# A change to a kernel

A Trainium2 kernel in raw Bass. Each change is traced through the code before it is run; then its result is given, and at the end why.

## The inputs

The reference program's inputs, by name, type and shape:

~~~text
x: float32 [625, 1024]
src: int32 [20000]
dst: int32 [20000]
edge_type_2: int32 [20000]
edge_type_8: int32 [20000]
L0_gnn_ln_weight: float32 [1024]
L0_gnn_W_rel: float32 [2, 1024, 286]
L0_gnn_W_root: float32 [1024, 286]
L0_gnn_conv_bias: float32 [286]
L0_gnn_wo_weight: float32 [286, 1024]
L1_gnn_weight: float32 [8, 1024, 1024]
L1_gnn_root: float32 [1024, 1024]
L1_gnn_bias: float32 [1024]
L1_gnn_w_gate: float32 [2048, 1024]
L1_gnn_b_gate: float32 [1024]
~~~

## The kernel

This version passes the check below. Parts that the changes do not touch are left out, as marked.

~~~python
from contextlib import ExitStack
import concourse.bass as bass
from concourse import mybir
ALU = mybir.AluOpType
ACT = mybir.ActivationFunctionType
AX = mybir.AxisListType
F32 = mybir.dt.float32
F16 = mybir.dt.float16
I32 = mybir.dt.int32
RMAX = bass.bass_isa.ReduceOp.max
P = 128
NODES, D = 625, 1024
NT = -(-NODES // P)
NPAD = NT * P
TAIL = NODES - (NT - 1) * P
DC = D // P
HALF = D // 2
# ... lines 18 to 20 left out
R0, R1 = 2, 8
# ... lines 22 to 28 left out
WCOLS = WIN * (R0 + R1)
# ... lines 30 to 40 left out
X_GAIN = 2.0 ** 9
PROD_GAIN = 2.0 ** -17
EPS_RMS, EPS_LN = 1e-6, 1e-5
U_W0, U_WO, U_ROOT, U_REL = 0, 1, 2, 4
F3 = (1 + R0) * F
FH = F3 // 2
U_GX = U_REL + 2 * R1
U_GU = U_GX + 2
UNITS = U_GU + 2
def build(nc, x_d, src_d, dst_d, t2_d, t8_d, lnw_d, wrel_d, wroot_d, cb_d, wo_d,
          w1_d, root_d, b1_d, wg_d, bg_d, out_d):
    with ExitStack() as ctx:
        def sb(name, shape, dt):
            return ctx.enter_context(nc.sbuf_tensor(name, shape, dt))
        def ps(name, shape, dt):
            return ctx.enter_context(nc.psum_tensor(name, shape, dt))
        def sem(name):
            return ctx.enter_context(nc.semaphore(name))
        x = sb("x", [P, NT, D], F32)
        u_mem = sb("u_mem", [P, NT * D], F32)
        xT = sb("xT", [P, 2, DC, NPAD], F16)
        stage = sb("stage", [P, 2, DC * HALF], F32)
        wsplit = sb("wsplit", [P, 2, 2, DC * HALF], F16)
        p_mem = sb("p_mem", [P, 2 * NT * HALF], F32)
        c_mem = sb("c_mem", [P, R1 * NT * NPAD], F16)
        vec = sb("vec", [P, D], F32)
        convb = sb("convb", [P, F], F32)
        ident = sb("ident", [P, P], F32)
        iota_src = sb("iota_src", [P, NPAD], F16)
        iota_win = sb("iota_win", [P, WCOLS], F16)
        win_base = sb("win_base", [P, NWIN], F32)
        keyT = sb("keyT", [EC, CH, 3], F32)
        ones = sb("ones", [P, 1], F16)
        eps = sb("eps", [P, 3], F32)
# ... lines 75 to 81 stand in the diff
        am = sb("am", [P, 2], F32)
        ar = sb("ar", [P, 2], F32)
        lnmax = sb("lnmax", [P, 1], F32)
        rowmax = sb("rowmax", [P, 2, NT], F32)
        ss = sb("ss", [P, NT], F32)
        std = sb("std", [P, 3, NT], F32)
        rstd = sb("rstd", [P, 3, NT], F32)
        stats = sb("stats", [P, 2, NT, 2, 6], F32)
        mv = sb("mv", [P, 2, NT, 2], F32)
        coef0 = sb("coef0", [P, R0, NT], F32)
        coef = sb("coef", [P, NT], F32)
        cy = sb("cy", [P, NT], F32)
        cz = sb("cz", [P, 2, NT], F32)
        ci = sb("ci", [P, 4], F32)
        shift = sb("shift", [P, NT], F32)
        u = u_mem[:, :].rearrange("p (t d) -> p t d", t=NT)
        w_cnt = R0 * NT * NPAD // 2
        cnt2 = u_mem[:, 0:w_cnt].bitcast(F16).rearrange("p (r s n) -> p r s n", r=R0, s=NT)
        acc0 = u_mem[:, w_cnt:w_cnt + NT * FPAD].rearrange("p (t f) -> p t f", t=NT)
        cnt8 = c_mem[:, :].rearrange("p (r s n) -> p r s n", r=R1, s=NT)
        us = c_mem[:, 0:2 * NT * D].bitcast(F32).rearrange("p (t d) -> p t d", t=NT)
        uT = c_mem[:, 2 * NT * D:4 * NT * D].rearrange("p (a c n) -> p a c n", a=2, c=DC)
        gate_land = c_mem[:, 4 * NT * D:4 * NT * D + DC * HALF]
# ... lines 105 to 112 left out
        w_q = NT * R0 * F // 2
        q_part = [st_mem[:, a * w_q:(a + 1) * w_q].bitcast(F16).rearrange("p (s f) -> p s f", s=NT) for a in range(2)]
        root_stage = xT[:, :, :, :].rearrange("p a c n -> p (a c n)")[:, 0:2 * DC * HALF].bitcast(F32)
        wo_at = 2 * DC * HALF - FC * D
# ... lines 117 to 121 left out
        w_p = NT * HALF
        p_part = [[p_mem[:, s * w_p + a * w_p // 2:s * w_p + (a + 1) * w_p // 2].bitcast(F16).rearrange(
            "p (t f) -> p t f", t=NT) for a in range(2)] for s in range(2)]
        zx = [p_mem[:, s * w_p:(s + 1) * w_p].rearrange("p (t f) -> p t f", t=NT) for s in range(2)]
# ... lines 126 to 131 left out
        sc_f, rows_f, lnsc_f = sc[:, :, :].bitcast(F32), rows[:, :, :, :].bitcast(F32), lnsc[:, :].bitcast(F32)
        psP = ps("psP", [P, NT, 512], F32)
        psA = ps("psA", [P, 2, 512], F32)
        psC = ps("psC", [P, 512], F32)
# ... lines 136 to 151 left out
        keyT_ready = sem("keyT_ready")
        bounds_ready = sem("bounds_ready")
        bounds_max = sem("bounds_max")
        table_ready = sem("table_ready")
        onehot_free = sem("onehot_free")
        onehot_ready = sem("onehot_ready")
        chunk_ready = sem("chunk_ready")
        win_counted = sem("win_counted")
        counts_padded = sem("counts_padded")
# ... lines 161 to 167 stand in the diff
        turned = sem("turned")
        turned_hi = sem("turned_hi")
        turned_split = sem("turned_split")
        wsum_ready = sem("wsum_ready")
        max_ready = sem("max_ready")
        scale_step = sem("scale_step")
        whi_ready = sem("whi_ready")
        wlo_ready = sem("wlo_ready")
        w_used = sem("w_used")
# ... lines 177 to 197 left out
        p_full = sem("p_full")
        p_hi = sem("p_hi")
        p_done = sem("p_done")
        coef_ready = sem("coef_ready")
# ... lines 202 to 204 left out
        us_ready = sem("us_ready")
        tanh_ready = sem("tanh_ready")
        z_full = sem("z_full")
        z_done = sem("z_done")
        out_ready = sem("out_ready")
        out_stored = sem("out_stored")
        block = ctx.enter_context(nc.Block())
        def unit_weights(i, slot):
            st, hi, lo = flat_weights(i, slot)
            c = FC if i == U_WO else DC
            return [v.rearrange("p (c f) -> p c f", c=c) for v in (st, hi, lo)]
        def flat_weights(i, slot):
            n = DC * F3 if i == U_W0 else FC * D if i == U_WO else DC * HALF
            if i == U_W0:
                return st_mem[:, 0:n], sp_mem[:, 0:n], sp_mem[:, n:2 * n]
            st = st_mem[:, wo_at:wo_at + n] if i == U_WO else root_stage if i == U_ROOT else stage[:, slot, :]
            return st, wsplit[:, slot, 0, 0:n], wsplit[:, slot, 1, 0:n]
        def scale_col(i, slot):
            return i if i <= U_WO else 2 + slot
        def blocks_of(t):
            k = AHEAD
            for n in BLOCKS:
                yield [(t * sum(BLOCKS) + (k + m), (k + m) % 2) for m in range(n)]
                k += n
        def by_twos(engine, j0, j1, window):
            if j1 - j0 > 3:
                with engine.Fori(0, (j1 - j0) // 2) as it:
                    for b in range(2):
                        window(2 * it + (j0 + b), (j0 + b) % 2)
# ... lines 234 to 239 stand in the diff
        @block.sync
        def _(sp):
            for a, v in enumerate((src_d, dst_d, t8_d, t2_d)):
                sp.dma_start(edges[:, a, :, :], v.rearrange("(h p e) -> p h e", p=CP, e=EC)).then_inc(edges_loaded, 16)
            sp.dma_start(x[:, 0:NT - 1, :], x_d[0:(NT - 1) * P, :].rearrange("(t p) d -> p t d", p=P)).then_inc(x_loaded, 16)
            sp.wait_ge(x_padded, 1)
            sp.dma_start(x[0:TAIL, NT - 1, :], x_d[(NT - 1) * P:NODES, :]).then_inc(x_loaded, 16)
            sp.dma_start(vec[:, :], lnw_d.partition_broadcast(P)).then_inc(lnw_loaded, 16)
            def by_chunk(v):
# ... lines 249 to 255 left out
            def load(i, slot, src):
                sp.wait_ge(wlo_ready, i - 1)
                sp.dma_start(unit_weights(REL, slot)[0], src).then_inc(stage_full[slot], 16)
            sp.wait_ge(wlo_ready, 1)
            sp.wait_ge(wo_padded, 1)
            st_wo = unit_weights(U_WO, 1)[0]
            sp.dma_start(st_wo[:, 0:FC - 1, :], by_chunk(wo_d[0:(FC - 1) * P, :])).then_inc(stage_full[1], 16)
            sp.dma_start(st_wo[0:F - (FC - 1) * P, FC - 1, :], wo_d[(FC - 1) * P:F, :]).then_inc(wo_tail_loaded, 16)
            sp.wait_ge(w_used, 1)
            sp.dma_start(unit_weights(U_ROOT, 0)[0], by_chunk(root_d[:, 0:HALF])).then_inc(stage_full[0], 16)
            load(U_ROOT + 1, 1, by_chunk(root_d[:, HALF:D]))
            sp.wait_ge(agg0_full, NT * R0)
            w1_v = w1_d.rearrange("r (c p) f -> p (r c) f", p=P)
            with sp.Fori(0, R1) as r:
                for h in range(2):
                    load(U_REL + 2 * r + h, h, w1_v[:, bass.ts(r, DC), h * HALF:(h + 1) * HALF])
            sp.wait_ge(p_done, 2 * NT)
            sp.dma_start(vec[:, :], bg_d.partition_broadcast(P)).then_inc(gate_bias_loaded, 16)
            for k, top in ((U_GX, D), (U_GU, 0)):
                for h in range(2):
                    load(k + h, h, by_chunk(wg_d[top:top + D, h * HALF:(h + 1) * HALF]))
            for t in range(NT):
                n = P if t < NT - 1 else TAIL
                sp.wait_ge(out_ready, t + 1)
# ... lines 280 to 282 left out
        def _(pool):
# ... lines 284 to 295 left out
            nc.gpsimd.iota(iota_win[:, 0:WIN * R1].rearrange("p (w r) -> p w r", r=R1), pattern=[[16, WIN], [1, R1]],
                           base=0, **loose).then_inc(consts_ready, 1)
            nc.gpsimd.iota(iota_win[:, WIN * R1:WCOLS].rearrange("p (w r) -> p w r", r=R0), pattern=[[16, WIN], [1, R0]],
# ... lines 299 to 304 left out
            nc.gpsimd.memset(cnt8[:, :, :, NPAD - WPAD:NPAD], 0.0).then_inc(counts_padded, 1)
# ... lines 306 to 309 left out
            def unit_max(i, slot):
                pool.wait_ge(wsum_ready, i + 1)
                pool.sem_inc(pool_turns, 1)
# ... lines 313 to 315 left out
            nc.gpsimd.memset(unit_weights(U_WO, 1)[0][:, FC - 1, :], 0.0).then_inc(wo_padded, 1)
            unit_max(U_WO, 1)
# ... lines 318 to 321 left out
        def _(act):
# ... lines 323 to 325 left out
            act.wait_ge(sumsq_ready, NT)
            act.wait_ge(consts_ready, 12)
            nc.scalar.activation(std[:, 0, :], ss[:, :], ACT.Sqrt, bias=eps[:, 0:1], scale=1.0 / D).then_inc(rms_std_ready, 1)
            def split_hi(k, t, dst, gain):
                if k == 1:
                    act.wait_ge(wlo_ready, U_ROOT + 1)
                for g in range(2):
                    n = 2 * NT * k + 2 * t + g
                    act.wait_ge(turned, n + 1)
# ... lines 335 to 359 stand in the diff
            def copy_window(j, b):
                for bank, s0, s1 in ((2 * b, 0, 3), (2 * b + 1, 3, NT)):
                    w = psP[:, bank, 0:(s1 - s0) * WCOLS].rearrange("p (s k) -> p s k", k=WCOLS)
                    w8 = w[:, :, 0:WIN * R1].rearrange("p s (w r) -> p s r w", r=R1)
                    w2 = w[:, :, WIN * R1:WCOLS].rearrange("p s (w r) -> p s r w", r=R0)
                    o8 = cnt8[:, :, s0:s1, bass.ts(j, WIN)].rearrange("p r s w -> p s r w")
                    o2 = cnt2[:, :, s0:s1, bass.ts(j, WIN)].rearrange("p r s w -> p s r w")
                    nc.scalar.activation(o8, w8, ACT.Copy)
                    last = nc.scalar.activation(o2, w2, ACT.Copy)
# ... lines 369 to 381 left out
            def q_high(t, h):
                act.wait_ge(q_full, 2 * t + h + 1)
                src, cols = ((psA[:, 0, F:FH], slice(0, FH - F)), (psA[:, 1, 0:FH], slice(FH - F, F3 - F)))[h]
                nc.scalar.activation(q_part[0][:, t, cols], src, ACT.Copy, scale=PROD_GAIN).then_inc(q_hi, 1)
            split_hi(0, 0, xT, 1.0)
            copy_windows(0, 1)
            split_hi(0, 1, xT, 1.0)
            split_hi(0, 2, xT, 1.0)
            copy_windows(1, 2)
            split_hi(0, 3, xT, 1.0)
            split_hi(0, 4, xT, 1.0)
            weight_sum(U_W0, 0, 48)
            copy_windows(2, 4)
            weight_hi(U_W0, 0)
# ... lines 396 to 405 left out
            def copy_tiles(copy):
# ... lines 407 to 409 left out
                weight_sum(U_WO, 1, slot_load(U_WO))
# ... lines 411 to 415 left out
            weight_hi(U_WO, 1)
            def elu_exponential(t):
                act.wait_ge(agg0_done, R0 * t + R0)
# ... lines 419 to 427 left out
            weight_sum(U_ROOT, 0, slot_load(U_ROOT))
# ... lines 429 to 431 left out
            weight_hi(U_ROOT, 0)
            y_high(4)
            def ln_deviation(k, t):
                act.wait_ge(ln_var[k], t + 1)
                nc.scalar.activation(std[:, 1 + k, t:t + 1], mv[:, k, t, 1:2], ACT.Sqrt, bias=eps[:, 1:2]).then_inc(ln_std[k], 1)
            def x1_apply(t):
                act.wait_ge(ln_factors, 2 * t + 2)
                nc.scalar.activation(x[:, t, :], x[:, t, :], ACT.Identity, bias=shift[:, t:t + 1],
                                     scale=rstd[:, 1, t:t + 1]).then_inc(x1_ready, 1)
# ... lines 441 to 448 stand in the diff
                for t in tiles:
                    act.wait_ge(p_full, NT * (i - U_ROOT) + t + 1)
# ... lines 451 to 458 stand in the diff
                weight_sum(i + 1, 1 - slot, loads, REL)
                p_high(i, slot, range(0, 2), first)
                weight_hi(i + 1, 1 - slot, shape_of=REL)
                p_high(i, slot, range(2, NT), first)
            rel_step(U_REL, 0, slot_load(U_REL + 1), first=True)
            rel_step(U_REL + 1, 1, slot_load(U_REL + 2), first=True)
            rel_step(U_REL + 2, 0, slot_load(U_REL + 3))
            with act.Fori(0, R1 - 2) as k:
                for s in range(2):
                    rel_step(U_REL + 3 + 2 * k + s, 1 - s, slot_load(U_REL + 4 + s) + 16 * k)
            rel_step(U_GX - 1, 1, slot_load(U_GX))
            weight_sum(U_GX + 1, 1, slot_load(U_GX + 1))
            weight_hi(U_GX + 1, 1)
            weight_sum(U_GU, 0, slot_load(U_GU))
# ... lines 473 to 486 stand in the diff
                ln_deviation(1, t)
        @block.tensor
        def _(pe):
            pe.wait_ge(consts_ready, 1)
            pe.wait_ge(keys_ready, 5)
            for a in range(3):
                for h in range(2):
                    last = nc.tensor.transpose(psC[0:EC, (2 * a + h) * CP:(2 * a + h + 1) * CP], ekey[:, a, h, :], ident[0:CP, 0:CP])
            last.then_inc(keys_turned, 1)
            def turn(k, t, src, ready):
                pe.wait_ge(ready, t + 1)
                for g in range(2):
                    n = 2 * NT * k + 2 * t + g
                    if n >= 2:
                        pe.wait_ge(turned_split, n - 1)
                    for c in range(4):
                        last = nc.tensor.transpose(psA[:, g, c * P:(c + 1) * P],
                                                   src[:, t, (4 * g + c) * P:(4 * g + c + 1) * P], ident[:, :])
                    last.then_inc(turned, 1)
            pe.wait_ge(table_ready, 1)
            most_chunks = pe.value_load(most[0:1, 0:1], min_val=1, max_val=CH)
            def count_chunk(b, src, win, first):
                for s in range(NT):
                    col = (s % 3) * WCOLS
                    last = nc.tensor.matmul(psP[:, 2 * b + s // 3, col:col + WCOLS], src[:, s * P:(s + 1) * P], win,
                                            start=(first and s % 3 == 0), stop=False, skip_group_check=True)
                return last
            def count_pair(b, slot, first):
                count_chunk(b, ring_src[:, slot, 0, :], ring_win[:, slot, 0, :], first)
# ... lines 516 to 536 left out
            def product(out, lhs, i, slot, t, cols, part=None):
                _, hi, lo = unit_weights(i, slot)
                chunks = FC if i == U_WO else DC
                for c in part or range(chunks):
                    for a, w, first in ((0, hi, c == 0), (0, lo, False), (1, hi, False)):
                        last = nc.tensor.matmul(out, lhs[:, a, c, bass.ts(t, P)], w[:, c, cols],
                                                start=first, stop=(c == chunks - 1 and a == 1))
                return last
            def weights_ready(i):
                pe.wait_ge(whi_ready, i + 1)
                pe.wait_ge(wlo_ready, i + 1)
            def count_tile(t, count):
                for n, windows in enumerate(blocks_of(t)):
# ... lines 550 to 554 left out
                    if n == 0:
                        weights_ready(U_W0)
                        pe.wait_ge(turned_split, 2 * NT)
                    last = product(psA[:, h, 0:FH], xT, U_W0, 0, t, slice(h * FH, (h + 1) * FH),
# ... lines 559 to 561 left out
            turn(0, 0, xs, xs_ready)
            count_windows(0, 1)
            turn(0, 1, xs, xs_ready)
            turn(0, 2, xs, xs_ready)
            count_windows(1, 2)
            turn(0, 3, xs, xs_ready)
            turn(0, 4, xs, xs_ready)
            count_windows(2, AHEAD)
            with pe.If(most_chunks <= MEET):
                with pe.Fori(0, NT) as t:
                    count_tile(t, count_few)
            with pe.Else():
                with pe.Fori(0, NT) as t:
                    count_tile(t, count_any)
            degrees = psC[:, 0:(R1 + R0) * NT].rearrange("p (r t) -> p r t", t=NT)
            def degree(r, counts):
                for t in range(NT):
                    for s in range(NT):
# ... lines 580 to 585 stand in the diff
            for r in range(R0):
                last = degree(R1 + r, cnt2[:, r, :, :])
            last.then_inc(deg0_full, 1)
            pe.wait_ge(q_full, 2 * NT)
            pe.sem_inc(w_used, 1)
            pe.wait_ge(q_done, 3 * NT + 3)
            def aggregate0(t):
                for r in range(R0):
                    n = R0 * t + r
                    if n >= 3:
                        pe.wait_ge(agg0_done, n - 2)
                    for s in range(NT):
                        for a in range(2):
                            last = nc.tensor.matmul(psP[:, 2 + n % 3, 0:F], cnt2[:, r, s, t * P:(t + 1) * P],
# ... lines 600 to 609 left out
            def wo_product(t):
                if t == 0:
                    weights_ready(U_WO)
                else:
                    pe.wait_ge(agg0_done, NT * R0)
                pe.wait_ge(y_hi, t + 1)
                pe.wait_ge(y_lo, t + 1)
                for n in range(2 * t, 2 * t + 2):
                    if n >= NT:
                        pe.wait_ge(wo_added, n - NT + 1)
                    product(psP[:, n % NT, :], yT, U_WO, 1, t, slice(n % 2 * HALF, (n % 2 + 1) * HALF)).then_inc(wo_full, 1)
            def tile_product(i, slot, t, first=False):
# ... lines 622 to 630 stand in the diff
                pe.wait_ge(wo_added, NT + t + 1)
                pe.wait_ge(turned_split, 2 * NT + 2 * t + 2)
                tile_product(U_ROOT, 0, t, first=True)
            for t in range(NT - 1):
                aggregate0(t)
# ... lines 636 to 641 stand in the diff
            wo_product(1)
            turn_y(4)
            wo_product(2)
            pe.wait_ge(y_lo, NT)
            turn(1, 0, x, x1_ready)
            wo_product(3)
            wo_product(4)
# ... lines 649 to 665 stand in the diff
                    if not (first and t < 2):
                        pe.wait_ge(agg_done, NT * j + t - 1)
                    for s in range(NT):
                        for a in range(2):
# ... lines 670 to 714 stand in the diff
            def step(ins):
                steps[0] += 1
                ins.then_inc(dve_steps, 1)
                dve.wait_ge(dve_steps, steps[0])
            ts, stt, tt = nc.vector.tensor_scalar, nc.vector.scalar_tensor_tensor, nc.vector.tensor_tensor
            def exponents(dst, bits, least=EXP_LEAST):
                return (lambda: ts(dst[0], bits, EXP_MASK, None, ALU.bitwise_and),
                        lambda: ts(dst[1], dst[0], float(least * EXP_ONE), None, ALU.max),
                        lambda: ts(dst[2], dst[1], -1.0, float((254 + TOP) * EXP_ONE), ALU.mult, ALU.add),
                        lambda: ts(dst[3], dst[1], float(TOP * EXP_ONE), None, ALU.subtract))
# ... lines 725 to 735 left out
            stt(ekey[:, 1, :, :], edges[:, 1, :, :], 16.0, edges[:, 2, :, :], ALU.mult, ALU.add).then_inc(keys_ready, 1)
            stt(ekey[:, 2, :, :], edges[:, 1, :, :], 16.0, edges[:, 3, :, :], ALU.mult, ALU.add).then_inc(keys_ready, 1)
# ... lines 738 to 740 left out
            step(ts(ctmp[:, 4, :], ctmp[:, 2, :], 16.0, 16.0 * (WIN - 1), ALU.mult, ALU.subtract))
            step(ts(ctmp[:, 5, :], ctmp[:, 3, :], 16.0, None, ALU.mult))
            dve.wait_ge(consts_ready, 12)
            base = win_base[0:CP, :]
            for h in range(2):
                step(ts(wtmp[:, h, :], base, ctmp[:, 5, h:h + 1], None, ALU.is_le))
                step(stt(wtmp[:, 2 + h, :], base, ctmp[:, 4, h:h + 1], wtmp[:, h, :], ALU.is_ge, ALU.mult))
                step(ts(wtmp[:, 4 + h, :], wtmp[:, 2 + h, :], ctmp[:, 0, h:h + 1], None, ALU.mult))
                step(ts(wtmp[:, 6 + h, :], wtmp[:, 2 + h, :], ctmp[:, 1, h:h + 1], None, ALU.mult))
# ... lines 750 to 752 left out
            nc.vector.tensor_copy(keyT[:, :, :].rearrange("p k a -> p a k"),
                                  psC[0:EC, 0:3 * CH].rearrange("p (a k) -> p a k", a=3)).then_inc(keyT_ready, 1)
# ... lines 755 to 757 left out
            step(ts(row(12), row(10), -1.0, 200.0, ALU.mult, ALU.add))
            step(tt(row(13), row(11), row(12), ALU.subtract))
            pairs_i = wtmp[0:1, 14, :].bitcast(I32)
            step(ts(pairs_i, row(13), 0.5, 0.25, ALU.mult, ALU.add))
            step(ts(row(15), pairs_i, float(PAIRS), None, ALU.max))
            step(ts(row(16), row(15), -2.0, float(CH), ALU.mult, ALU.add))
            step(nc.vector.tensor_tensor_scan(row(17), row(22), row(15), 0.0, ALU.mult, ALU.add))
# ... lines 765 to 768 left out
            step(ts(table[:, :, 4], row(12), float(CH - MEET), None, ALU.min))
# ... lines 770 to 773 left out
            step(ts(vec[:, :], vec[:, :], lnsc_f[:, 2:3], LN_GAIN, ALU.mult, ALU.mult))
            def split_lo(k, t, dst, gain):
                for g in range(2):
                    n = 2 * NT * k + 2 * t + g
                    dve.wait_ge(turned_hi, n + 1)
                    hi = dst[:, 0, 4 * g:4 * g + 4, t * P:(t + 1) * P]
                    lo = dst[:, 1, 4 * g:4 * g + 4, t * P:(t + 1) * P]
                    stt(lo, psA[:, g, :].rearrange("p (c n) -> p c n", c=4), gain, hi,
                        ALU.mult, ALU.subtract).then_inc(turned_split, 1)
            def unit_scale(i, slot, shape_of=None):
                j = shape_of if shape_of is not None else i
                c = scale_col(j, slot)
                dve.wait_ge(max_ready, i + 1)
                for k, f in enumerate(exponents([sc[:, c, a:a + 1] for a in range(4)], ar[:, slot:slot + 1].bitcast(I32))):
                    if k in (1, 2):
                        dve.wait_ge(scale_step, 4 * i + k)
                    f().then_inc(scale_step, 1)
            def unit_lo(i, slot, shape_of=None):
                j = shape_of if shape_of is not None else i
                st, hi, lo = flat_weights(j, slot)
                dve.wait_ge(whi_ready, i + 1)
                stt(lo, st, sc_f[:, scale_col(j, slot), 2:3], hi, ALU.mult, ALU.subtract).then_inc(wlo_ready, 1)
            dve.sem_inc(onehot_free, RING)
            dve.sem_inc(win_counted, 2)
            dve.sem_inc(win_free, 2)
            dve.sem_inc(q_done, 3)
# ... lines 800 to 802 left out
            win8 = iota_win[0:EC, 0:WIN * R1]
            win2 = iota_win[0:EC, WIN * R1:WCOLS]
            def onehot_few(j, b):
                chunk = dve.value_load(table[0:1, j, 4:5], min_val=0, max_val=CH - MEET)
                wb = win_base[0:EC, bass.ts(j, 1)]
                dve.wait_ge(win_counted, j + 1)
                for a, w, cols in ((1, win8, slice(0, WIN * R1)), (2, win2, slice(WIN * R1, WCOLS))):
                    n = w.shape[1]
                    stt(oh_win[:, b, :, cols], w.unsqueeze(1).broadcast_to([EC, MEET, n]), wb,
                        keyT[:, bass.ds(chunk, MEET), a:a + 1].broadcast_to([EC, MEET, n]), ALU.add, ALU.is_equal)
                for k in range(MEET):
                    ts(oh_src[:, b, k, :], iota_src[0:EC, :], keyT[:, chunk + k, 0:1], None,
                       ALU.is_equal).then_inc(chunk_ready, 1)
            def onehot_any(j, b):
# ... lines 817 to 819 left out
                with dve.Fori(0, pairs) as p:
# ... lines 821 to 823 left out
                    wb = win_base[0:EC, bass.ts(j, 1)]
                    for e in range(2):
                        k = (chunk + 2 * p).with_bounds(min_val=0, max_val=CH - 2) + e
                        ts(ring_src[:, slot, e, :], iota_src[0:EC, :], keyT[:, k, 0:1], None, ALU.is_equal)
                        ts(ring_win[:, slot, e, 0:WIN * R1], win8, wb, keyT[:, k, 1:2], ALU.add, ALU.is_equal)
                        last = ts(ring_win[:, slot, e, WIN * R1:WCOLS], win2, wb, keyT[:, k, 2:3],
                                  ALU.add, ALU.is_equal)
# ... lines 831 to 836 left out
            def first_sums(t, h):
                dve.wait_ge(q_hi, 2 * t + (h + 1))
                if h == 0:
                    stt(acc0[:, t, 0:F], psA[:, 0, 0:F], ci[:, 0:1], convb[:, :], ALU.mult, ALU.add).then_inc(q_done, 1)
                src, cols = ((psA[:, 0, F:FH], slice(0, FH - F)), (psA[:, 1, 0:FH], slice(FH - F, F3 - F)))[h]
                stt(q_part[1][:, t, cols], src, PROD_GAIN, q_part[0][:, t, cols], ALU.mult, ALU.subtract).then_inc(q_done, 1)
            onehot_windows(0, 1)
            dve.wait_ge(rms_std_ready, 1)
            step(nc.vector.reciprocal(rstd[:, 0, :], std[:, 0, :]))
            for t in range(NT):
                stt(xs[:, t, :], x[:, t, :], rstd[:, 0, t:t + 1], vec[:, :], ALU.mult, ALU.mult).then_inc(xs_ready, 1)
            split_lo(0, 0, xT, 1.0)
            split_lo(0, 1, xT, 1.0)
            onehot_windows(1, 2)
            split_lo(0, 2, xT, 1.0)
            split_lo(0, 3, xT, 1.0)
            onehot_windows(2, 3)
            split_lo(0, 4, xT, 1.0)
            onehot_windows(3, 5)
            unit_scale(U_W0, 0)
            onehot_windows(5, FIRST)
            unit_lo(U_W0, 0)
            dve.wait_ge(wlo_ready, 1)
            nc.vector.memset(acc0[:, :, F:FPAD], 0.0).then_inc(acc_padded, 1)
            step(tt(ci[:, 0:1], sc_f[:, U_W0, 3:4], lnsc_f[:, 3:4], ALU.mult))
            step(ts(ci[:, 1:2], ci[:, 0:1], 1.0 / (LN_GAIN * PROD_GAIN), None, ALU.mult))
            step(ts(ci[:, 0:1], ci[:, 0:1], 1.0 / LN_GAIN, None, ALU.mult))
            dve.wait_ge(convb_loaded, 16)
            step(ts(convb[:, :], convb[:, :], 1.0, None, ALU.add))
            def onehot_tile(t, onehots, first=False):
                for n, windows in enumerate(blocks_of(t)):
                    if not (first and n == 0):
                        for j, b in windows:
                            onehots(j, b)
                    if n == 0 and not first:
# ... lines 872 to 874 left out
            def onehot_tiles(onehots):
                onehot_tile(0, onehots, first=True)
# ... lines 877 to 883 left out
            unit_scale(U_WO, 1)
            dve.wait_ge(deg0_full, 1)
            rc0 = rcnt0[:, :, :].rearrange("p r t -> p (r t)")
            step(ts(rc0, psC[:, R1 * NT:(R1 + R0) * NT], 1.0, None, ALU.max))
            step(nc.vector.reciprocal(rc0, rc0))
            step(ts(coef0[:, :, :].rearrange("p r t -> p (r t)"), rc0, ci[:, 1:2], None, ALU.mult))
            dve.wait_ge(acc_padded, 1)
            dve.wait_ge(q_done, 3 * NT + 3)
            def agg0_add(t):
                for r in range(R0):
                    n = R0 * t + r
# ... lines 895 to 897 left out
                    stt(acc0[:, t, 0:F], psP[:, 2 + n % 3, 0:F], coef0[:, r, t:t + 1], acc0[:, t, 0:F],
                        ALU.mult, ALU.add).then_inc(agg0_done, 1)
            def elu_end(t0, t1):
                for t in range(t0, t1):
                    dve.wait_ge(elu_exp, t + 1)
                    stt(acc0[:, t, 0:F], elu_tmp[:, t, :], 1.0, acc0[:, t, 0:F], ALU.min, ALU.max).then_inc(elu_done, 1)
# ... lines 904 to 906 left out
                for t in range(t0, t1):
                    ts(acc0[:, t, 0:F], acc0[:, t, 0:F], -1.0, rows_f[:, 0, 2, t:t + 1], ALU.add, ALU.mult).then_inc(y_ready, 1)
                ts(cy[:, t0:t1], rows_f[:, 0, 3, t0:t1], sc_f[:, U_WO, 3:4], None, ALU.mult).then_inc(cy_ready, 1)
# ... lines 910 to 918 left out
            unit_lo(U_WO, 1)
# ... lines 920 to 923 left out
            unit_scale(U_ROOT, 0)
# ... lines 925 to 927 left out
            def norm_stats(k, t, h):
                step(nc.vector.bn_stats(stats[:, k, t, h, :], x[:, t, h * HALF:(h + 1) * HALF]))
            def norm_var(k, t):
                nc.vector.bn_aggr(mv[:, k, t, :], stats[:, k, t, :, :].rearrange("p h s -> p (h s)")).then_inc(ln_var[k], 1)
            def norm_reciprocal(k, t):
                dve.wait_ge(ln_std[k], t + 1)
                dve.wait_ge(ln_var[k], t + 1)
                return nc.vector.reciprocal(rstd[:, 1 + k, t:t + 1], std[:, 1 + k, t:t + 1])
            def norm_apply(k, t, ready):
                step(norm_reciprocal(k, t))
                ts(x[:, t, :], x[:, t, :], mv[:, k, t, 0:1], rstd[:, 1 + k, t:t + 1], ALU.subtract, ALU.mult).then_inc(ready, 1)
            dve.wait_ge(x_doubled, NT)
            for t in range(NT):
                for h in range(2):
                    n = 2 * t + h
                    dve.wait_ge(wo_full, n + 1)
                    xv = x[:, t, h * HALF:(h + 1) * HALF]
                    dve.wait_ge(cy_ready, t // 2 + 1)
                    stt(xv, psP[:, n % NT, :], cy[:, t:t + 1], xv, ALU.mult, ALU.add).then_inc(wo_added, 1)
                    dve.wait_ge(wo_added, n + 1)
                    norm_stats(0, t, h)
                norm_var(0, t)
                norm_reciprocal(0, t).then_inc(ln_factors, 1)
                dve.wait_ge(ln_factors, 2 * t + 1)
# ... lines 952 to 961 stand in the diff
                if kind == "rel":
                    dve.wait_ge(p_hi, NT * (i - U_REL) + t + 1)
                    ins = stt(p_part[slot][1][:, t, :], src, PROD_GAIN, p_part[slot][0][:, t, :], ALU.mult, ALU.subtract)
                else:
                    dve.wait_ge(p_full, k)
# ... lines 967 to 985 stand in the diff
                for t in range(NT):
                    uv = u[:, t, h * HALF:(h + 1) * HALF]
                    dve.wait_ge(agg_full, NT * j + t + 1)
                    stt(uv, psA[:, (NT * h + t) % 2, :], coef[:, t:t + 1], uv, ALU.mult, ALU.add).then_inc(agg_done, 1)
            def plain_factor(i, slot):
                if i != U_ROOT:
                    dve.wait_ge(p_done, NT * (i - U_ROOT))
# ... lines 993 to 1009 stand in the diff
                evacuate(i, slot, 2, "rel")
                unit_lo(i + 1, 1 - slot, REL)
                evacuate(i, slot, 3, "rel")
                evacuate(i, slot, 4, "rel")
                if agg:
                    agg_add(agg[0], 1 - slot)
# ... lines 1016 to 1030 stand in the diff
            evacuate(U_GX, 0, 1, "gate", 0)
            evacuate(U_GX, 0, 2, "gate", 0)
            unit_lo(U_GX + 1, 1)
            evacuate(U_GX, 0, 3, "gate", 0)
            evacuate(U_GX, 0, 4, "gate", 0)
            unit_scale(U_GU, 0)
            agg_add(2 * R1 - 1, 1)
            plain_factor(U_GX + 1, 1)
            dve.wait_ge(agg_done, 2 * R1 * NT)
# ... lines 1040 to 1071 stand in the diff
        "L1_gnn_b_gate"]
def kernel(**inputs):
    import numpy as np
    import concourse.bacc as bacc
    from concourse.bass_utils import run_bass_kernel_spmd
    nc = bacc.Bacc("TRN2", target_bir_lowering=False, num_devices=1)
    arrays, args = {}, []
    for name in _INS:
        a = np.ascontiguousarray(inputs[name])
# ... lines 1081 to 1086 left out
~~~

## The check

Each version is built for the chip and then run in the instruction-level simulator with its race detector on. The run must end, and the outputs must be finite and agree with the reference within bounds. A version can fail by a data race, a semaphore race, a deadlock, NaN or inf, wrong values, a read of memory that it has not written, or a refusal by the build. The simulator fills memory that was never written with NaN and refuses most reads of bytes that still belong to an earlier tile.

## Change 1, to the kernel above

~~~diff
--- before.py
+++ after.py
@@ -75,7 +75,7 @@
         table = sb("table", [1, NWIN, 5], I32)
         most = sb("most", [1, 1], I32)
         rcnt0 = sb("rcnt0", [P, R0, NT], F32)
-        rcnt = sb("rcnt", [P, NT], F32)
+        rcnt = sb("rcnt", [P, R1, NT], F32)
         sc = sb("sc", [P, 4, 4], I32)
         rows = sb("rows", [P, 2, 4, NT], I32)
         lnsc = sb("lnsc", [P, 4], I32)
@@ -161,7 +161,6 @@
         win_free = sem("win_free")
         deg0_full = sem("deg0_full")
         deg_full = sem("deg_full")
-        rcnt_step = sem("rcnt_step")
         sumsq_ready = sem("sumsq_ready")
         rms_std_ready = sem("rms_std_ready")
         xs_ready = sem("xs_ready")
@@ -234,6 +233,10 @@
                 j0 = j1 - (j1 - j0) % 2
             for j in range(j0, j1):
                 window(j, j % 2)
+        GATE = [(0, 0), (1, 0), (0, 1), (1, 1)] + [(t, h) for t in range(2, NT) for h in range(2)]
+        def gate_turn(n):
+            t, h = GATE[n]
+            return 2 * t + h
         REL = U_REL
         def slot_load(i):
             return 16 * (i // 2) + 48 if i % 2 == 0 else 16 * (i // 2 + 1)
@@ -335,25 +338,28 @@
                     nc.scalar.activation(dst[:, 0, 4 * g:4 * g + 4, t * P:(t + 1) * P],
                                          psA[:, g, :].rearrange("p (c n) -> p c n", c=4),
                                          ACT.Copy, scale=gain).then_inc(turned_hi, 1)
+            def slot_used(i, j):
+                if j <= U_ROOT + 1 and j != REL:
+                    act.wait_ge(w_used, 2 if j == U_ROOT + 1 else 1)
+                else:
+                    act.wait_ge(p_full, NT * (i - (U_ROOT + 1)))
             def weight_sum(i, slot, loads, shape_of=None):
                 j = shape_of if shape_of is not None else i
                 st, land, _ = flat_weights(j, slot)
                 act.wait_ge(stage_full[slot], loads)
                 if j == U_WO:
                     land = wo_land
-                elif j == U_ROOT:
-                    act.wait_ge(w_used, 1)
                 elif j == U_GU + 1:
                     land = gate_land
                 elif j != U_W0:
-                    act.wait_ge(w_used, i - 1)
+                    slot_used(i, j)
                 nc.scalar.activation(land, st, ACT.Abs, accum_out=am[:, slot:slot + 1]).then_inc(wsum_ready, 1)
             def weight_hi(i, slot, shape_of=None):
                 j = shape_of if shape_of is not None else i
                 st, hi, _ = flat_weights(j, slot)
                 act.wait_ge(scale_step, 4 * i + 4)
                 if j in (U_WO, U_GU + 1):
-                    act.wait_ge(w_used, i if j == U_WO else i - 1)
+                    slot_used(i, j)
                 nc.scalar.activation(hi, st, ACT.Copy, scale=sc_f[:, scale_col(j, slot), 2:3]).then_inc(whi_ready, 1)
             act.wait_ge(table_ready, 1)
             most_chunks = act.value_load(most[0:1, 0:1], min_val=1, max_val=CH)
@@ -441,8 +447,14 @@
             for t in range(NT):
                 ln_deviation(0, t)
                 x1_apply(t)
-                if t >= 1:
+                if t == 2:
+                    split_hi(1, 0, xT, X_GAIN)
+                if t >= 2:
                     split_hi(1, t - 1, xT, X_GAIN)
+                if t == 2:
+                    weight_sum(U_ROOT + 1, 1, slot_load(U_ROOT + 1))
+                if t == 3:
+                    weight_hi(U_ROOT + 1, 1)
             split_hi(1, NT - 1, xT, X_GAIN)
             def p_high(i, slot, tiles, first=False):
                 j = i - U_REL
@@ -451,8 +463,6 @@
                     if t == 0 and not first:
                         act.wait_ge(agg_full, NT * (j - 1))
                     nc.scalar.activation(p_part[slot][0][:, t, :], psP[:, t, :], ACT.Copy, scale=PROD_GAIN).then_inc(p_hi, 1)
-            weight_sum(U_ROOT + 1, 1, slot_load(U_ROOT + 1))
-            weight_hi(U_ROOT + 1, 1)
             weight_sum(U_REL, 0, slot_load(U_REL), REL)
             weight_hi(U_REL, 0)
             def rel_step(i, slot, loads, first=False):
@@ -473,14 +483,18 @@
             act.wait_ge(row_scaled, 1)
             for t in range(NT):
                 nc.scalar.activation(us[:, t, :], u[:, t, :], ACT.Copy, scale=rows_f[:, 1, 2, t:t + 1]).then_inc(us_ready, 1)
+            split_hi(2, 0, uT, 1.0)
             weight_hi(U_GU, 0)
             weight_sum(U_GU + 1, 1, slot_load(U_GU + 1))
-            for t in range(NT):
+            split_hi(2, 1, uT, 1.0)
+            def u_tanh(t):
                 act.wait_ge(us_ready, t + 1)
                 nc.scalar.activation(u[:, t, :], u[:, t, :], ACT.Tanh).then_inc(tanh_ready, 1)
-            split_hi(2, 0, uT, 1.0)
+            for t in range(3):
+                u_tanh(t)
             weight_hi(U_GU + 1, 1)
-            split_hi(2, 1, uT, 1.0)
+            for t in range(3, NT):
+                u_tanh(t)
             for t in range(NT):
                 if t + 2 < NT:
                     split_hi(2, t + 2, uT, 1.0)
@@ -580,6 +594,9 @@
                         last = nc.tensor.matmul(degrees[:, r, t:t + 1], counts[:, s, t * P:(t + 1) * P], ones[:, :],
                                                 start=(s == 0), stop=(s == NT - 1))
                 return last
+            def degrees8(r0, r1):
+                for r in range(r0, r1):
+                    degree(r, cnt8[:, r, :, :]).then_inc(deg_full, 1)
             pe.wait_ge(win_free, NWIN + 2)
             pe.wait_ge(keyT_ready, 1)
             pe.wait_ge(counts_padded, 2)
@@ -622,9 +639,6 @@
                 if not first:
                     pe.wait_ge(p_done, NT * (i - U_ROOT - 1) + t + 1)
                 product(psP[:, t, :], xT, REL, slot, t, slice(0, HALF)).then_inc(p_full, 1)
-            def unit_used(i):
-                pe.wait_ge(p_full, NT * (i - U_ROOT + 1))
-                pe.sem_inc(w_used, 1)
             def root_product(t):
                 if t == 0:
                     weights_ready(U_ROOT)
@@ -636,6 +650,7 @@
             turn_y(0)
             turn_y(1)
             aggregate0(NT - 1)
+            degrees8(0, 3)
             wo_product(0)
             turn_y(2)
             turn_y(3)
@@ -649,17 +664,16 @@
             pe.wait_ge(wo_full, 2 * NT)
             pe.sem_inc(w_used, 1)
             turn(1, 1, x, x1_ready)
+            degrees8(3, R1)
             for t in range(2, NT):
                 root_product(t - 2)
                 turn(1, t, x, x1_ready)
             root_product(NT - 2)
             root_product(NT - 1)
-            unit_used(U_ROOT)
             def products(i, slot):
                 weights_ready(i)
                 for t in range(NT):
                     tile_product(i, slot, t)
-                unit_used(i)
             def aggregate(j, r, h, first=False):
                 pe.wait_ge(p_done, NT * (j + U_REL - U_ROOT + 1))
                 for t in range(NT):
@@ -670,45 +684,46 @@
                             last = nc.tensor.matmul(psA[:, (NT * h + t) % 2, :], cnt8[:, r, s, t * P:(t + 1) * P],
                                                     p_part[h][a][:, s, :], start=(s == 0 and a == 0), stop=(s == NT - 1 and a == 1))
                     last.then_inc(agg_full, 1)
-            def degree8(r):
-                degree(r, cnt8[:, r, :, :]).then_inc(deg_full, 1)
             products(U_ROOT + 1, 1)
             pe.wait_ge(turned_split, 4 * NT)
             products(U_REL, 0)
-            degree8(0)
             products(U_REL + 1, 1)
             aggregate(0, 0, 0, first=True)
             products(U_REL + 2, 0)
             aggregate(1, 0, 1)
             with pe.Fori(0, R1 - 2) as k:
-                degree8(k + 1)
                 products(U_REL + 3 + 2 * k, 1)
                 aggregate(2 + 2 * k, k + 1, 0)
                 products(U_REL + 4 + 2 * k, 0)
                 aggregate(3 + 2 * k, k + 1, 1)
-            degree8(R1 - 1)
             products(U_GX - 1, 1)
             aggregate(2 * R1 - 2, R1 - 1, 0)
             products(U_GX, 0)
             aggregate(2 * R1 - 1, R1 - 1, 1)
-            products(U_GX + 1, 1)
-            pe.wait_ge(p_done, NT * (U_GU - U_ROOT))
             pe.wait_ge(agg_done, NT * 2 * R1)
-            def gate_product(t):
+            for t in range(NT):
+                tile_product(U_GX + 1, 1, t)
+                if t in (1, 3):
+                    turn(2, t // 2, us, us_ready)
+            def gate_product(n):
+                t, h = GATE[n]
                 pe.wait_ge(turned_hi, 4 * NT + 2 * t + 2)
                 pe.wait_ge(turned_split, 4 * NT + 2 * t + 2)
-                for h in range(2):
-                    n = 2 * t + h
-                    if t == 0:
-                        weights_ready(U_GU + h)
-                    if n >= NT:
-                        pe.wait_ge(z_done, n - NT + 1)
-                    product(psP[:, n % NT, :], uT, REL, h, t, slice(0, HALF)).then_inc(z_full, 1)
-            turn(2, 0, us, us_ready)
-            for t in range(NT):
+                if t == 0:
+                    weights_ready(U_GU + h)
+                if n >= NT:
+                    pe.wait_ge(z_done, 1 + gate_turn(n - NT))
+                product(psP[:, n % NT, :], uT, REL, h, t, slice(0, HALF)).then_inc(z_full, 1)
+            pe.wait_ge(p_done, NT * (U_GU - U_ROOT))
+            gate_product(0)
+            turn(2, 2, us, us_ready)
+            for n in range(1, 4):
+                gate_product(n)
+            for t in range(2, NT):
                 if t + 1 < NT:
                     turn(2, t + 1, us, us_ready)
-                gate_product(t)
+                gate_product(2 * t)
+                gate_product(2 * t + 1)
         @block.vector
         def _(dve):
             steps = [0]
@@ -952,10 +967,15 @@
                 ts(shift[:, t:t + 1], mv[:, 0, t, 0:1], rstd[:, 1, t:t + 1], -1.0, ALU.mult, ALU.mult).then_inc(ln_factors, 1)
                 if t == 0:
                     y_low(4)
+                if t == 2:
                     unit_lo(U_ROOT, 0)
-                else:
+                    split_lo(1, 0, xT, X_GAIN)
+                if t >= 2:
                     split_lo(1, t - 1, xT, X_GAIN)
+                if t == 3:
+                    unit_scale(U_ROOT + 1, 1)
             split_lo(1, NT - 1, xT, X_GAIN)
+            unit_lo(U_ROOT + 1, 1)
             def evacuate(i, slot, t, kind, h=0):
                 k = NT * (i - U_ROOT) + t + 1
                 src = psP[:, t, :]
@@ -967,19 +987,10 @@
                     dst = u[:, t, h * HALF:(h + 1) * HALF] if kind == "root" else zx[h][:, t, :]
                     ins = stt(dst, src, ci[:, 3:4], vec[:, h * HALF:(h + 1) * HALF], ALU.mult, ALU.add)
                 ins.then_inc(p_done, 1)
-            def reciprocals(r, first):
-                if not first:
-                    dve.wait_ge(coef_ready, 2 * r)
-                dve.wait_ge(deg_full, r + 1)
-                ts(rcnt[:, :], degrees[:, r, :], 1.0, None, ALU.max).then_inc(rcnt_step, 1)
-                dve.wait_ge(rcnt_step, 2 * r + 1)
-                nc.vector.reciprocal(rcnt[:, :], rcnt[:, :]).then_inc(rcnt_step, 1)
-                dve.wait_ge(rcnt_step, 2 * r + 2)
-            degrees = psC[:, 0:(R1 + R0) * NT].rearrange("p (r t) -> p r t", t=NT)
-            def agg_coef(j, slot, first=False):
-                if not first:
+            def agg_coef(j, r, slot):
+                if not (isinstance(j, int) and j == 0):
                     dve.wait_ge(agg_done, NT * j)
-                ts(coef[:, :], rcnt[:, :], sc_f[:, scale_col(REL, slot), 3:4], 1.0 / (X_GAIN * PROD_GAIN),
+                ts(coef[:, :], rcnt[:, r, :], sc_f[:, scale_col(REL, slot), 3:4], 1.0 / (X_GAIN * PROD_GAIN),
                    ALU.mult, ALU.mult).then_inc(coef_ready, 1)
             def agg_add(j, h):
                 dve.wait_ge(coef_ready, j + 1)
@@ -993,17 +1004,15 @@
                 step(ts(ci[:, 3:4], sc_f[:, scale_col(REL, slot), 3:4], 1.0 / X_GAIN, None, ALU.mult))
             def root_step(i, slot):
                 plain_factor(i, slot)
-                evacuate(i, slot, 0, "root", slot)
-                unit_scale(i + 1, 1 - slot, REL)
-                evacuate(i, slot, 1, "root", slot)
-                unit_lo(i + 1, 1 - slot, REL)
-                for t in range(2, NT):
+                for t in range(NT):
                     evacuate(i, slot, t, "root", slot)
+                    if slot and t == 0:
+                        unit_scale(i + 1, 1 - slot, REL)
+                    if slot and t == 1:
+                        unit_lo(i + 1, 1 - slot, REL)
             def rel_step(i, slot, agg=None):
                 if agg:
-                    if slot:
-                        reciprocals(agg[1], agg[2])
-                    agg_coef(agg[0], 1 - slot, agg[2])
+                    agg_coef(agg[0], agg[1], 1 - slot)
                 evacuate(i, slot, 0, "rel")
                 unit_scale(i + 1, 1 - slot, REL)
                 evacuate(i, slot, 1, "rel")
@@ -1016,15 +1025,19 @@
             dve.wait_ge(bias_loaded, 16)
             root_step(U_ROOT, 0)
             root_step(U_ROOT + 1, 1)
+            dve.wait_ge(deg_full, R1)
+            rc = rcnt[:, :, :].rearrange("p r t -> p (r t)")
+            step(ts(rc, psC[:, 0:R1 * NT], 1.0, None, ALU.max))
+            step(nc.vector.reciprocal(rc, rc))
             rel_step(U_REL, 0)
-            rel_step(U_REL + 1, 1, (0, 0, True))
-            rel_step(U_REL + 2, 0, (1, 0, False))
+            rel_step(U_REL + 1, 1, (0, 0))
+            rel_step(U_REL + 2, 0, (1, 0))
             with dve.Fori(0, R1 - 2) as k:
-                rel_step(U_REL + 3 + 2 * k, 1, (2 + 2 * k, k + 1, False))
-                rel_step(U_REL + 4 + 2 * k, 0, (3 + 2 * k, k + 1, False))
-            rel_step(U_GX - 1, 1, (2 * R1 - 2, R1 - 1, False))
+                rel_step(U_REL + 3 + 2 * k, 1, (2 + 2 * k, k + 1))
+                rel_step(U_REL + 4 + 2 * k, 0, (3 + 2 * k, k + 1))
+            rel_step(U_GX - 1, 1, (2 * R1 - 2, R1 - 1))
             dve.wait_ge(gate_bias_loaded, 16)
-            agg_coef(2 * R1 - 1, 1)
+            agg_coef(2 * R1 - 1, R1 - 1, 1)
             plain_factor(U_GX, 0)
             evacuate(U_GX, 0, 0, "gate", 0)
             unit_scale(U_GX + 1, 1)
@@ -1040,32 +1053,34 @@
             for t in range(NT):
                 step(nc.vector.tensor_reduce(rowmax[:, 1, t:t + 1], u[:, t, :], AX.X, ALU.max, apply_absolute_value=True))
             row_scales([rows[:, 1, a, :] for a in range(4)], rowmax[:, 1, :].bitcast(I32), row_scaled)
+            split_lo(2, 0, uT, 1.0)
             unit_lo(U_GU, 0)
             step(ts(cz[:, 0, :], rows_f[:, 1, 3, :], sc_f[:, scale_col(REL, 0), 3:4], None, ALU.mult))
             for t in range(NT):
                 evacuate(U_GX + 1, 1, t, "gate", 1)
+            split_lo(2, 1, uT, 1.0)
             unit_scale(U_GU + 1, 1)
-            split_lo(2, 0, uT, 1.0)
             unit_lo(U_GU + 1, 1)
             dve.wait_ge(scale_step, 4 * UNITS)
             step(ts(cz[:, 1, :], rows_f[:, 1, 3, :], sc_f[:, scale_col(REL, 1), 3:4], None, ALU.mult))
             for t in range(NT):
-                if t + 1 < NT:
-                    split_lo(2, t + 1, uT, 1.0)
+                if t + 2 < NT:
+                    split_lo(2, t + 2, uT, 1.0)
                 dve.wait_ge(tanh_ready, t + 1)
                 step(tt(u[:, t, :], u[:, t, :], x[:, t, :], ALU.subtract))
                 for h in range(2):
                     n = 2 * t + h
                     cols = slice(h * HALF, (h + 1) * HALF)
-                    dve.wait_ge(z_full, n + 1)
-                    stt(zx[h][:, t, :], psP[:, n % NT, :], cz[:, h, t:t + 1], zx[h][:, t, :], ALU.mult, ALU.add).then_inc(z_done, 1)
+                    at = GATE.index((t, h))
+                    dve.wait_ge(z_full, at + 1)
+                    stt(zx[h][:, t, :], psP[:, at % NT, :], cz[:, h, t:t + 1], zx[h][:, t, :], ALU.mult, ALU.add).then_inc(z_done, 1)
                     dve.wait_ge(z_done, n + 1)
                     step(tt(zx[h][:, t, :], zx[h][:, t, :], u[:, t, cols], ALU.mult))
                     step(stt(x[:, t, cols], x[:, t, cols], 2.0, zx[h][:, t, :], ALU.mult, ALU.add))
                     norm_stats(1, t, h)
+                    if t and h == 0:
+                        norm_apply(1, t - 1, out_ready)
                 norm_var(1, t)
-                if t:
-                    norm_apply(1, t - 1, out_ready)
             norm_apply(1, NT - 1, out_ready)
 _INS = ["x", "src", "dst", "edge_type_2", "edge_type_8", "L0_gnn_ln_weight", "L0_gnn_W_rel", "L0_gnn_W_root",
         "L0_gnn_conv_bias", "L0_gnn_wo_weight", "L1_gnn_weight", "L1_gnn_root", "L1_gnn_bias", "L1_gnn_w_gate",
~~~

### Trace

1. Hunks in order.
 - `rcnt` grows from [P, NT] to [P, R1, NT]; `rcnt_step` goes.
 - `GATE` and `gate_turn` are new.
 - `slot_used` makes most ACT weight waits use `p_full`, not `w_used`.
 - ACT's x1 loop starts `split_hi(1, ...)` at t=2 and takes in unit 3's `weight_sum` and `weight_hi`.
 - ACT's tail moves `split_hi(2, 0/1)` and splits the tanh loop.
 - PE: `degrees8(0, 3)` and `degrees8(3, R1)` run early into psC; `unit_used` goes; U_GX+1 tiles interleave with `turn(2, ...)`; gate products follow `GATE` over psP banks.
 - DVE: `unit_lo(U_ROOT)`, `split_lo(1, 0)` and unit 3's scale and lo move; one reciprocal covers all 40 degrees; `agg_coef` takes r; the gate tail uses `at`, and `norm_apply` moves up.

2. Numbers: NT=5, NPAD=640, R1=8. Units: 0 W0, 1 WO, 2 and 3 root, 4 to 19 rel, 20 and 21 GX, 22 and 23 GU, so UNITS=24. `rcnt` gains 160-20=140 bytes per partition. The total cannot be formed, since several size constants are left out; the growth is small.

3. Who still increments `w_used`? PE has two `sem_inc`: after `q_full` 10 and after `wo_full` 10. `slot_used(2,2)` asks 1, `slot_used(3,3)` asks 2, WO's `weight_hi` asks 1. Every printed wait is reachable. Lines 396 to 431 are partly hidden and not judged.

4. Does `p_full >= NT*(i-3)` protect a slot? Unit m ends at `p_full` = 5(m-1). Slot reuse by i needs unit i-2, which ends at 5(i-3). First i=4: 5, unit 2 done. Middle i=10: 35, unit 8 done. Last i=23: 100, unit 21 done. Each increment rides on the product's last matmul, and matmuls complete in program order, so all reads of hi and lo are over. With `shape_of=REL`, j is the int 4, so the comparison is static even in the Fori.

5. Can the x1 phase deadlock? PE `turn(1,0)` is n=10,11 and needs `turned_split` 9 and 10, present from k=0. `wo_product(4)` needs `wo_added` 4 and 5; count 5 is DVE t=2, h=0, which precedes `split_lo(1,0)` there. Then PE waits `wo_full` 10, increments `w_used` to 2 and does `turn(1,1)`, n=12, needing 11. ACT at t=2 does `split_hi(1,0)`, waiting `wlo_ready` 3; DVE gives it by `unit_lo(U_ROOT, 0)` just before `split_lo(1, 0)`. `whi_ready` 3 came before the loop. So 11 and 12 arrive, `turn(1,1)` goes, and `split_hi(1,1)` and `split_lo(1,1)` follow.

6. Next trips. After `split_hi(1,1)` ACT runs `weight_sum(3)`: `w_used` 2 holds, and `load(3)` waited only for `wlo_ready` 2. At t=3 DVE needs `turned_hi` 15 and 16; ACT supplies them from `turn(1,2)`, which follows `root_product(0)` (`wo_added` 6, `turned_split` 12, both reached at DVE t=2). DVE then does `unit_scale(3)` with `max_ready` 4, and ACT's `weight_hi(3)` gets `scale_step` 16. At t=4, `root_product(1)` needs `wo_added` 7 and `turned_split` 14, both there. ACT's tile order is 0,1,2,3,4, each once, so `turned_hi` counts stay in step.

7. Does the delayed `unit_lo(U_ROOT)` expose root_stage, which lies in xT? `split_hi` with k=1 still waits `wlo_ready` 3, and `split_lo` waits `turned_hi`. No xT write of this phase precedes the last read.

8. Is unit 3's scale clobbered early, or does it clobber? It writes sc column 3; root unit 2 uses column 2 through `ci[:, 3:4]`. Column 2 is rewritten by `unit_scale(4)` in `root_step(3)` at t=0, after root_step(2). scale_step order 2, 3, 4 is kept, and `wlo_ready` rises 3, 4, 5.

9. Degrees: does psC hold something live when `degrees8(0, 3)` starts? DVE reads columns 40 to 49 in `step(ts(rc0, ...))` before `agg0_add`. PE's `aggregate0(4)` has n up to 9, needing `agg0_done` 7, so that read is complete. This also rules out a bank collision with DVE. Each degree column is a finished five-matmul group, so the next `start`, which clears has_written bits but not data (the Trainium skill, PSUM), hurts none. cnt8 is complete, because PE waited `win_free` NWIN+2 and `counts_padded` 2.

10. The DVE reader waits `deg_full` R1=8, all groups done; `step` orders max, reciprocal and use. `rc` is 40 contiguous columns, one PSUM input, fp32 SBUF output: legal. `rcnt[:, r, :]` with r=k+1 indexes 1 to 6 in the loop, 7 after it. The removed `coef_ready, 2*r` wait guarded rewriting rcnt, which no longer happens. `coef` still waits `agg_done` NT*j except at int j=0.

11. `products(U_GX + 1, 1)` became a bare loop of `tile_product`, so `weights_ready(21)` is gone. Are hi and lo of unit 21 ordered? The loop follows `pe.wait_ge(agg_done, NT * 2 * R1)`, 80. Its last five increments come from DVE `agg_add(15, 1)`, issued after `unit_lo(U_GX + 1, 1)`, which itself waited `whi_ready` 22. These increments ride on later DVE instructions of a queue that the Trainium skill calls strict FIFO (TensorE page), and DVE in between ran `unit_scale(U_GU)`, whose waits on `scale_step` 89 and 90 also need later DVE instructions to complete. So hi and lo have landed.

12. Does that wait on 80 lock? DVE's path to `agg_add(15)` needs unit 20's products (issued earlier), `whi_ready` 22 (`p_full` 90), `max_ready` 23 (`p_full` 95), and aggregate 15. None needs unit 21.

13. `turn(2,0)` comes after tiles 0 and 1 of unit 21, needing `p_done` 91 and 92, done. It writes psA after all 80 adds. `us_ready` 1 needs `row_scaled`, which DVE reaches before any unit 21 evacuation. ACT `split_hi(2,0)` then DVE `split_lo(2,0)` give `turned_split` 22, so `turn(2,1)` (21, 22) proceeds after tile 3; tile 4 follows and the evacuations finish. `split_hi(2,1)` on ACT follows `weight_sum(23)`, which needs `wlo_ready` 22 for its load only. No cycle.

14. `weight_hi(23)` follows three tanh and waits `scale_step` 96 and `p_full` 100. DVE's `unit_scale(23)` follows `split_lo(2,1)`, so it is served. gate_land (c_mem 20480 to 24576) is clear of uT (10240 to 20480) and us.

15. Gate products. n=0 uses weights 22. `turn(2,2)` needs `turned_split` 23 and 24, given by `split_lo(2,1)`. n=2 is (0,1), waiting weights 23; n=3 is (1,1). Banks: n=5 reuses bank 0, z_done 1; n=6 reuses bank 1, (1,0), 3; n=7 bank 2, (0,1), 2; n=8 bank 3, (1,1), 4; n=9 bank 4, (2,0), 5. DVE's z_done order is 2t+h, matching each. DVE at (0,1) waits `z_full` 3 and reads bank 2; at (1,0) `at`=1, bank 1. Right banks throughout.

16. DVE t=0 waits `split_lo(2,2)`, from `turn(2,2)` before n=1. t=1 waits `turn(2,3)`, after n=3. t=2 waits `turn(2,4)`, after n=5, needing z_done 1. ACT's `split_hi(2,3)` follows `ln_deviation(1,0)`, fed by `norm_var(1,0)` at DVE t=0. `norm_apply(1,t-1)` in the middle of t touches only tile t-1. Nothing blocks.

17. Weighing: no fault found. The riskiest access is PE's read of unit 21's weights without its own wait; `pe.wait_ge(agg_done, NT * 2 * R1)` closes it through DVE order. What remains is the hidden lines and the 140 bytes. The forecast is a pass.

Verdict before the run: it passes the check (chance of passing: 87 in 100).

### Result

The version passed the check.

## Why change 1 passed

A near version deadlocked:

~~~text
DeadlockException: Deadlock detected!
simulate(): machine quiescent with 40 timeline(s) still parked — deadlock:
  core 0 I-1167: parked on SemWait { wait: SyncWait { sync_type: semaphore, id: 139, ant_name: Some("wlo_ready"), wait_mode: sem_ge_imm, wait_value: Some(3), wait_reg: None }, receive_overhead_ns: 4 }
  core 0 I-12710: parked on SemWait { wait: SyncWait { sync_type: semaphore, id: 160, ant_name: Some("ln_std0"), wait_mode: sem_ge_imm, wait_value: Some(3), wait_reg: None }, receive_overhead_ns: 11 }
[cut]
~~~

From that version to this one:

~~~diff
--- before.py
+++ after.py
@@ -448,5 +448,7 @@
                 ln_deviation(0, t)
                 x1_apply(t)
-                if t >= 1:
+                if t == 2:
+                    split_hi(1, 0, xT, X_GAIN)
+                if t >= 2:
                     split_hi(1, t - 1, xT, X_GAIN)
                 if t == 2:
~~~

The easiest break is the handshake inside the x1 loop, because ACT and DVE feed each other tile by tile. `split_hi(1, 0, xT, X_GAIN)` waits for `wlo_ready` 3, since k is 1. DVE raises that count with `unit_lo(U_ROOT, 0)`, now under `if t == 2:`, after `norm_reciprocal(0, 2)` has waited for `ln_std[0]` 3. ACT gives that third count in `ln_deviation(0, 2)`.

The lines that keep it right are ACT's `if t == 2:` before `split_hi(1, 0, ...)` and `if t >= 2:`: `ln_deviation(0, t)` and `x1_apply(t)` at t=2 are issued first, so DVE can reach its `unit_lo`.

The near version had `if t >= 1:`. ACT then parks at t=1 in `split_hi(1, 0)` and never issues `ln_deviation(0, 2)`. The message shows both ends: `wlo_ready` at 3 and `ln_std0` at 3. Pairing them with ACT and DVE comes from the code, as the message names no engine. In the kernel before the change `if t >= 1:` was safe, because `unit_lo(U_ROOT, 0)` stood under DVE's `if t == 0:`.

The deciding rule comes from the code and message: a wait must not precede, on its own engine, an instruction its increment depends on.

The trace in hindsight. The forecast was right. Step 5 decided it: "ACT at t=2 does `split_hi(1,0)`, waiting `wlo_ready` 3; DVE gives it by `unit_lo(U_ROOT, 0)`". It left out the other half, DVE's wait for `ln_std[0]` 3, which `ln_deviation(0, 2)` meets just before. Step 17 ranked unit 21's weight read as riskiest; the near run shows a tighter place in the x1 loop.

Step 2 left the space total open because size constants are left out, and step 3 left lines 396 to 431 unjudged; the pass settles both for the build and, on the paths that it ran, for the simulator. Running on a chip: not run.

To carry over. When a producer is moved to a later trip of a loop in which two engines wait on each other, check that the consumer's wait comes after every instruction, on its own engine, that the producer's engine still needs before it reaches the producer.
